# A change to a kernel

A Trainium2 kernel in raw Bass for eight cores. Each change is traced through the code before it is run; then its result is given, and at the end why.

## The inputs

From the reference program:

~~~python
kernel_name = 'mk_seq_postln_d1_jaxref_4096_993f40'
def setup_inputs(seed: int = 0):
    np.random.seed(seed)
    _w = jnp.asarray
    def _L0_attn_setup():
        import jax, jax.numpy as jnp
        import numpy as np
        import math
        HIDDEN = 4096
        N_HEADS = 32
        N_KV_HEADS = 8
        HEAD_DIM = HIDDEN // N_HEADS
        GROUPS = N_HEADS // N_KV_HEADS
        ROPE_THETA = 10000.0
        TOKEN_BUDGET = 128
        INIT_BUDGET = 128
        RECENT_BUDGET = 128
        CHUNK = 16
        B, S = (1, 2048)
        def _rotate_half(x):
            x1, x2 = jnp.split(x, 2, axis=-1)
            return jnp.concatenate([-x2, x1], axis=-1)
        def _rope(seq_len, dtype):
            inv_freq = 1.0 / ROPE_THETA ** (jnp.arange(0, HEAD_DIM, 2, dtype=jnp.float32) / HEAD_DIM)
            freqs = jnp.arange(seq_len, dtype=jnp.float32)[:, None] * inv_freq[None, :]
            emb = jnp.concatenate([freqs, freqs], axis=-1)
            return (jnp.cos(emb).astype(dtype), jnp.sin(emb).astype(dtype))
        key = jax.random.key(seed)
        ks = jax.random.split(key, 5)
        sc = 0.02
        return {'hidden_states': jax.random.normal(ks[0], (B, S, HIDDEN), dtype=jnp.float32), 'wq': jax.random.normal(ks[1], (N_HEADS * HEAD_DIM, HIDDEN), dtype=jnp.float32) * sc, 'wk': jax.random.normal(ks[2], (N_KV_HEADS * HEAD_DIM, HIDDEN), dtype=jnp.float32) * sc, 'wv': jax.random.normal(ks[3], (N_KV_HEADS * HEAD_DIM, HIDDEN), dtype=jnp.float32) * sc, 'wo': jax.random.normal(ks[4], (HIDDEN, N_HEADS * HEAD_DIM), dtype=jnp.float32) * sc}
    _L0_attn_in = _L0_attn_setup()
    def _L0_ffn_setup():
        import jax, jax.numpy as jnp
        import numpy as np
        BATCH, SEQ, D = (2, 2048, 4096)
        K, TOPK, RANK = (64, 16, 16)
        ALPHA = 32.0
        SCALING = ALPHA / RANK
        key = jax.random.key(seed)
        k1, k2, k3, k4 = jax.random.split(key, 4)
        x = jax.random.normal(k1, (BATCH, SEQ, D), dtype=jnp.float32)
        A = jax.random.normal(k2, (K, RANK, D), dtype=jnp.float32) * 0.02
        B = jax.random.normal(k3, (K, D, RANK), dtype=jnp.float32) * 0.02
        Wr = jax.random.normal(k4, (K, D), dtype=jnp.float32) * 0.02
        return {'x': x, 'A': A, 'B': B, 'Wr': Wr}
    _L0_ffn_in = _L0_ffn_setup()
    _d = {
        "L0_attn_hidden_states": _L0_attn_in["hidden_states"],
        "L0_attn_wq": _L0_attn_in["wq"],
        "L0_attn_wk": _L0_attn_in["wk"],
        "L0_attn_wv": _L0_attn_in["wv"],
        "L0_attn_wo": _L0_attn_in["wo"],
        "L0_ffn_A": _L0_ffn_in["A"],
        "L0_ffn_B": _L0_ffn_in["B"],
        "L0_ffn_Wr": _L0_ffn_in["Wr"],
    }
    _x0 = _d["L0_attn_hidden_states"]
    _d["L0_attn_hidden_states"] = jax.random.normal(jax.random.fold_in(jax.random.key(seed), 1), (4, 2048, 4096), dtype=_x0.dtype)
    del _x0
    return _d
~~~

## The kernel

This version passes the check below. Parts that the changes do not touch are left out, as marked.

~~~python
import numpy as np
import contextlib
import concourse.bass as bass
import concourse.mybir as mybir
from concourse.bass_utils import run_bass_kernel_spmd
F32 = mybir.dt.float32
BF16 = mybir.dt.bfloat16
AF = mybir.ActivationFunctionType
ALU = mybir.AluOpType
AX = mybir.AxisListType
NEG = -1e30
D = 4096
HD = 128
NH = 32
NKV = 8
S = 2048
NUNIT = 8
OWN = 1024
SCALE = 1.0 / float(np.sqrt(HD))
ORDER = [7, 0, 6, 1, 5, 2, 4, 3]
NSTEP = NH * NUNIT
def _unit(n):
    return ORDER[n % NUNIT]
def _halves(i):
    return [min(1024, 256 * (i + 1) - 1024 * a) for a in range(1 if i < 4 else 2)]
def _mids(i):
    if i == 0:
        return []
    return [(0, 2 * i)] if i <= 4 else [(0, 8), (8, 2 * i - 8)]
def _sums(counts):
    return [0] + np.cumsum(counts).tolist()
HALF = _sums([len(_halves(_unit(n))) for n in range(NSTEP)])
PIECE_STEP = [n for n in range(NSTEP) for w in _halves(_unit(n))]
MULT = _sums([len(_mids(_unit(n))) for n in range(NSTEP)])
MASKED = _sums([1 if _unit(n) else 0 for n in range(NSTEP)])
def _items(q):
    return [("K", 0)] + [("Q", 0)] * (q % 2) + [("K", 1)] + [("V", x) for x in range(4)]
ITEMS = [(q, kind, x) for q in range(4) for kind, x in _items(q)]
NFIRST = len(ITEMS)
FIRST_ROPES = [item for item in ITEMS if item[1] != "V"]
FIRST_BANK = {("K", 0): 0, ("K", 1): 1, ("Q", 0): 2, ("V", 0): 4, ("V", 1): 5, ("V", 2): 6, ("V", 3): 7}
def _jobs():
    jobs = []
    for g in range(NKV):
        if g > 1:
            jobs += [("K", g, q, 6 * g) for q in range(4)]
        if g > 0:
            jobs += [("V", g, q, 6 * g + 1) for q in range(4)]
        for x in range(4):
            if g or x:
                jobs += [("Q", 4 * g + x, hf, 6 * g + 2 + x) for hf in range(2)]
    return jobs
JOBS = _jobs()
ROPES = [len(FIRST_ROPES) + k for k in _sums([1 if kind != "V" else 0 for kind, g, x, b in JOBS])]
VALS = _sums([1 if kind == "V" else 0 for kind, g, x, b in JOBS])
NBLOCK = 48
RING = [b for b in range(4, NBLOCK) if b != 6]
BLOCK_END = {b: j for j, (kind, g, x, b) in enumerate(JOBS)}
Q_READY = {g: ROPES[j + 1] for j, (kind, g, x, b) in enumerate(JOBS) if kind == "Q" and x == 1}
Q_READY[0] = len(FIRST_ROPES)
PER_HEAD = [4, 3, 3, 3] + [4] * (NH - 4)
NEAR_LAST = [FIRST_ROPES.index((q, "K", 1)) for q in range(4)] + [
    ROPES[j] for j, (kind, g, x, b) in enumerate(JOBS) if kind == "K"]
def _near(kind, g, x):
    return x if g < 2 else 4 * (g - 1) + x
def _count(kind):
    return 128 if kind == "V" else 32
FEED_SHARE = {7: 5.0, 0: 1.7, 6: 4.2, 1: 2.5, 5: 3.8, 2: 2.9, 4: 3.4, 3: 3.3}
def _plan():
# ... lines 70 to 73 left out
    tail = False
    for n in range(NSTEP + 3):
        row = [0, 0]
        if n < NSTEP:
            jobs_here = PER_HEAD[n // NUNIT]
            for p in range(2):
                target += jobs_here * FEED_SHARE[_unit(n)] / total / 2
                while j < len(JOBS) and j + m / _count(JOBS[j][0]) < target - 1e-6:
                    if m == _count(JOBS[j][0]) // 2 and j > 0:
                        rots[j - 1] = (n, p)
                    m += 1
                    row[p] += 1
                    if m == _count(JOBS[j][0]):
                        ends[j] = (n, p)
                        j, m = j + 1, 0
                if j == len(JOBS) and not tail and ends[j - 1] < (n, p):
                    rots[j - 1] = (n, p)
                    row[p] += 1
                    tail = True
        feed.append(row)
    return feed, ends, rots
FEED, JOB_END, ROT_AT = _plan()
LAST_JOB = JOB_END[len(JOBS) - 1][0]
NSPILL = 28
PART_FROM = 243
def _part_plan():
    feed, ends = [[0, 0] for n in range(NSTEP + 3)], {}
    slots = range(PART_FROM, NSTEP)
    total = sum(FEED_SHARE[_unit(n)] for n in slots)
    target, done = 0.0, 0
    for n in slots:
        for p in range(2):
            target += FEED_SHARE[_unit(n)] / total / 2
            upto = min(NUNIT * NSPILL, int(round(target * NUNIT * NSPILL)))
            for k in range(done, upto):
                if k % NSPILL == NSPILL - 1:
                    ends[k // NSPILL] = (n, p)
            feed[n][p] = upto - done
            done = upto
    return feed, ends
PART_FEED, PART_END = _part_plan()
def _jobs_at(table, n, p, kinds):
    return [j for j in range(len(JOBS)) if table[j] == (n, p) and JOBS[j][0] in kinds]
def _transposes():
    order = [("x", u, g) for u in (0, 1) for g in range(4)]
    for u in range(NUNIT):
        order += [("x", u + 2, g) for g in range(4) if u + 2 < NUNIT]
        if u:
            order.append(("h", u - 1, 0))
    order.append(("h", NUNIT - 1, 0))
    return {key: k for k, key in enumerate(order)}
TT = _transposes()
class Tensors:
    pass
def _drams(nc):
    t = Tensors()
    din = lambda n, sh, dt=F32: nc.dram_tensor(n, sh, dt, kind="ExternalInput").ap()
    t.xo = din("xo", [OWN, D])
    t.xk = din("xk", [4, 128, 32 * 512])
    t.wall = din("wall", [NBLOCK, 128, 32 * 128])
    t.wop = din("wop", [32, 128, 8 * 512])
    t.ap = din("ap", [8, 128, 4 * 1024])
    t.wrp = din("wrp", [128, 32 * 64])
    t.bp = din("bp", [8, 128, D])
    t.ownp = din("ownp", [HD, 2, OWN])
    t.nearp = din("nearp", [4, HD, 2, 256])
    t.cneg0 = din("cneg0", [128, 128], BF16)
    t.cneg = din("cneg", [128, 128], BF16)
    t.tri = din("tri", [128, 128], BF16)
    t.initm = din("initm", [128, 128], BF16)
    t.ident = din("ident", [128, 128], BF16)
    t.rotPT = din("rotPT", [128, 128], BF16)
    t.y = nc.dram_tensor("y", [OWN, D], F32, kind="ExternalOutput").ap()
    t.oscr = nc.dram_tensor("oscr", [128, NUNIT, NH, 128], BF16, kind="Internal").ap()
    t.x1scr = nc.dram_tensor("x1scr", [OWN, D], F32, kind="Internal").ap()
    t.abscr = nc.dram_tensor("abscr", [16, 128, D], BF16, kind="Internal").ap()
    return t
def _allocate(nc, t):
    keep = contextlib.ExitStack()
    sb = lambda n, sh, dt: keep.enter_context(nc.sbuf_tensor(n, sh, dt))
    t.identb = sb("identb", [128, 128], BF16)
    with contextlib.ExitStack() as s:
        sb = lambda n, sh, dt: s.enter_context(nc.sbuf_tensor(n, sh, dt))
# ... lines 157 to 159 left out
        with contextlib.ExitStack() as a:
            a.enter_context(nc.sbuf_tensor("V0skip", [128, 16, 130], BF16))
            t.wq1b = a.enter_context(nc.sbuf_tensor("wq1b", [128, 16 * 128], BF16))
        t.V = [sb(f"V{j}", [128, 16, 130], BF16) for j in range(2)]
        t.Q = [sb(f"Q{j}", [128, OWN], BF16) for j in range(2)]
        with contextlib.ExitStack() as a:
            t.wq1a = a.enter_context(nc.sbuf_tensor("wq1a", [128, 16 * 128], BF16))
        t.Q += [sb("Q2", [128, OWN], BF16)]
        t.OT = sb("OT", [128, NUNIT, 128], BF16)
        t.tab = sb("tab", [HD, 2, 6, 256], F32)
        with contextlib.ExitStack() as a:
            t.wq0 = a.enter_context(nc.sbuf_tensor("wq0", [128, 32 * 128], BF16))
            t.wk1 = a.enter_context(nc.sbuf_tensor("wk1", [128, 32 * 128], BF16))
        t.E = [sb(f"E{j}", [128, 1024], BF16) for j in range(4)]
        t.PT = [sb(f"PT{j}", [128, 8, 128], BF16) for j in range(4)]
        t.Osb = [sb(f"Osb{j}", [128, OWN], BF16) for j in range(2)]
        t.kb = sb("kb", [128, 512], BF16)
        t.m1 = sb("m1", [128, 512], F32)
        t.cneg0b = sb("cneg0b", [128, 128], BF16)
        t.cnegb = sb("cnegb", [128, 128], BF16)
        t.trib = sb("trib", [128, 128], BF16)
        t.initb = sb("initb", [128, 128], BF16)
        t.rotb = sb("rotb", [128, 128], BF16)
        t.Cm = sb("Cm", [128, 128], F32)
        t.M01 = sb("M01", [128, 128], BF16)
        t.wm = sb("wm", [128, 128], BF16)
        t.t8 = sb("t8", [128, 8], F32)
        t.ngm = [sb(f"ngm{j}", [128, 1], F32) for j in range(2)]
        t.rz = [sb(f"rz{j}", [128, 1], F32) for j in range(2)]
    with contextlib.ExitStack() as s:
        t.pS = [s.enter_context(nc.psum_tensor(f"pS{j}", [128, 1024], F32)) for j in range(2)]
        t.pp = [s.enter_context(nc.psum_tensor(f"pp{j}", [128, 512], F32)) for j in range(2)]
        t.po = [s.enter_context(nc.psum_tensor(f"po{j}", [128, 512], F32)) for j in range(2)]
    with contextlib.ExitStack() as s:
        t.ps = [s.enter_context(nc.psum_tensor(f"ps{j}", [128, 512], F32)) for j in range(8)]
    with contextlib.ExitStack() as s:
        sb = lambda n, sh, dt: s.enter_context(nc.sbuf_tensor(n, sh, dt))
        with contextlib.ExitStack() as a:
            t.OTr = a.enter_context(nc.sbuf_tensor("OTr", [128, NUNIT, NH, 128], BF16))
        with contextlib.ExitStack() as a:
            t.A = [a.enter_context(nc.sbuf_tensor(f"A{j}", [128, 4 * 1024], BF16)) for j in range(8)]
        t.Y = [sb(f"Y{j}", [128, D], F32) for j in range(4)]
        with contextlib.ExitStack() as a:
            t.wo = [a.enter_context(nc.sbuf_tensor(f"wo{j}", [128, 8 * 512], BF16)) for j in range(4)]
        t.B = [sb(f"B{j}", [128, D], BF16) for j in range(4)]
        with contextlib.ExitStack() as a:
            t.part = [a.enter_context(nc.sbuf_tensor(f"part{j}", [128, 512], F32)) for j in range(NUNIT)]
        t.xz = [sb(f"xz{j}", [128, D], F32) for j in range(2)]
        t.z = [sb(f"z{j}", [128, D], BF16) for j in range(NUNIT)]
        t.hgT = [sb(f"hgT{j}", [128, 1024], BF16) for j in range(4)]
        t.wr = sb("wr", [128, 32 * 64], BF16)
        t.bns = sb("bns", [128, 8, 6], F32)
        t.mv = [sb(f"mv{j}", [128, 2], F32) for j in range(2)]
        t.sd = [sb(f"sd{j}", [128, 1], F32) for j in range(2)]
        t.eps = sb("eps", [128, 1], F32)
        t.rstd = [sb(f"rstd{j}", [128, 1], F32) for j in range(2)]
        t.nmr = [sb(f"nmr{j}", [128, 1], F32) for j in range(2)]
        t.R = sb("R", [128, 64], F32)
        t.rep = sb("rep", [128, 64], F32)
        t.t8a = sb("t8a", [128, 8], F32)
        t.t8b = sb("t8b", [128, 8], F32)
        t.ngmr = sb("ngmr", [128, 1], F32)
        t.ee = sb("ee", [128, 64], F32)
        t.g0 = sb("g0", [128, 64], F32)
        t.zg = sb("zg", [128, 1], F32)
        t.rzg = sb("rzg", [128, 1], F32)
        t.G = sb("G", [128, 64], F32)
    t.hg = [t.z[u][:, 0:1024] for u in range(NUNIT)]
    t.hT = [t.hgT[u][:] if u < 4 else t.z[u][:, 1024:2048] for u in range(NUNIT)]
    t.Bp = t.B + t.z[0:4]
    t.yb = [t.Y[u % 4] if u < 6 else t.xz[u % 2] for u in range(NUNIT)]
    with contextlib.ExitStack() as s:
        t.pb = [s.enter_context(nc.psum_tensor(f"pb{j}", [128, 512], F32)) for j in range(8)]
    with contextlib.ExitStack() as s:
        t.ptt = [s.enter_context(nc.psum_tensor(f"ptt{j}", [128, 1024], BF16)) for j in range(2)]
        with contextlib.ExitStack() as a:
            for j in range(2):
                a.enter_context(nc.psum_tensor(f"pskip{j}", [128, 512], F32))
            t.ph = [a.enter_context(nc.psum_tensor(f"ph{j}", [128, 1024], F32)) for j in range(2)]
    keep.close()
SEMS = (
    ["const", "bar", "ones", "cast"]
    + [f"w_in{j}{a}" for j in range(5) for a in "ab"] + [f"xk_in{j}" for j in range(32)] + ["st_mm", "v0_ev"]
    + ["p_mm", "kb_ok", "rot_mm", "m1_ok", "m2_ok", "rope_ok", "v_ev"]
    + ["s_mm", "cm_ok", "t8_ok", "ngm_ok", "m01_ok", "wm_ok", "exp_ok", "p_ok",
       "wn_ok", "n_ok", "pt_in0", "pt_in1", "pt_in2", "pt_in3", "near_in0", "near_in1", "av_mm", "rz_ok", "o_ev", "ot_tr", "o_out"]
    + [f"ot_in{u}" for u in range(NUNIT)] + ["wp_mm", "wp_ev", "xz_in0", "xz_in1", "wr_in"] + [f"wo_in{j}" for j in range(4)]
    + ["wo_mm", "pc_mm", "w7_mm", "zd_ok", "za_ok"]
    + ["res_ok", "bn_ok", "mv_ok", "eps_ok", "sd_ok", "rstd_ok", "nmr_ok", "x1b_ok", "x1f_ok", "x1_out", "tt_mm", "tt_ev"]
    + [f"a_in{j}" for j in range(8)] + [f"b_in{j}" for j in range(8)] + ["r_mm", "a_mm"]
    + ["rcp_ok", "ga_ok", "gn_ok", "gr_ok", "gb_ok", "ge_ok", "g0_ok", "gz_ok", "g_ok", "hg_ok"]
    + ["b_mm", "zz_ok", "y_ok"] + [f"y_in{j}" for j in range(6)] + [f"y_out{j}" for j in range(4)]
)
CONST_DMAS = 7
def _arrive(eng, s, stage):
    eng.nop().then_inc(s["bar"], 1)
    eng.wait_ge(s["bar"], 5 * stage)
def pe_rotate(te, t, s, r, bank):
    te.wait_ge(s["kb_ok"], r + 1)
    te.matmul(bank[:], t.rotb[:], t.kb[:], start=True, stop=True).then_inc(s["rot_mm"], 1)
def _own(t, x, ch):
    return t.X[:, 2 * x:2 * x + 2, ch, :].rearrange("p a (b c) -> p a b c", c=256)[:, :, :, 128:256]
def pe_start(te, t, s):
    for q in range(4):
        for k in range(8):
            te.wait_ge(s[f"xk_in{8 * q + k}"], 16)
            for kind, x in _items(q):
                bank = t.ps[FIRST_BANK[kind, x]]
                w = {("K", 0): t.wb[0], ("K", 1): t.wk1, ("Q", 0): t.wq0}.get((kind, x), t.wb[1])
                sem = {("K", 0): "w_in0", ("K", 1): "w_in3", ("Q", 0): "w_in2"}.get((kind, x), "w_in1")
                if k % 4 == 0 and x < 2 and q < 2:
                    te.wait_ge(s[sem + "ab"[k // 4]], 16)
                if k == 0 and kind == "V" and q > 0:
                    te.wait_ge(s["v0_ev"], 4 * (q - 1) + x + 1)
# ... lines 274 to 287 left out
                if k == 7:
                    ins.then_inc(s["st_mm"], 1)
        for r, item in enumerate(FIRST_ROPES):
            if item[0] == q:
                pe_rotate(te, t, s, r, t.ps[FIRST_BANK[item[1:]]])
def pe_projection(te, t, s):
    for j, (kind, g, x, blk) in enumerate(JOBS):
        bank = t.pp[j % 2]
        place = RING.index(blk) if blk != 3 else 0
# ... lines 297 to 303 left out
        for m in range(_count(kind)):
# ... lines 305 to 322 left out
            yield
    pe_rotate(te, t, s, ROPES[len(JOBS) - 1], t.pp[(len(JOBS) - 1) % 2])
    yield
def pe_partial(te, t, s):
    for u in range(NUNIT):
        bank = t.pp[(len(JOBS) + u) % 2]
        te.wait_ge(s[f"ot_in{u}"], 16)
        if u < 2:
            te.wait_ge(s["rope_ok"], ROPES[len(JOBS) - 1 + u])
        else:
            te.wait_ge(s["wp_ev"], u - 1)
        for hh in range(NSPILL):
# ... lines 335 to 342 left out
            yield
def pe_scores(te, t, s, n):
    i, h = _unit(n), n // NUNIT
    q = t.Q[h % 3][:, i * 128:(i + 1) * 128]
    kk = t.K[(h // 4) % 2]
    if n % NUNIT == 0:
        te.wait_ge(s["rope_ok"], Q_READY[h])
    for a, width in enumerate(_halves(i)):
        k = HALF[n] + a
        ps = t.pS[k % 2]
        last = a == len(_halves(i)) - 1
        if k >= 2:
            te.wait_ge(s["exp_ok"], k - 1)
        for c in range(0, width, 512):
            wd = min(512, width - c)
            ins = te.matmul(ps[:, c:c + wd], q, kk[:, a * 1024 + c:a * 1024 + c + wd],
                            start=True, stop=True)
        if a == 0:
            ins = te.matmul(ps[:, 0:128], t.identb[:], t.cneg0b[:], start=False, stop=True, skip_group_check=True)
        if last:
            ins = te.matmul(ps[:, width - 128:width], t.identb[:], t.cnegb[:], start=False, stop=True,
                            skip_group_check=True)
        ins.then_inc(s["s_mm"], 1)
def pe_output(te, t, s, n):
    i, h = _unit(n), n // NUNIT
    if n % 32 == 0 and n > 0:
        te.wait_ge(s["v_ev"], 4 * (h // 4))
        te.wait_ge(s["ones"], 2)
    if n > 1:
        te.wait_ge(s["o_ev"], n - 1)
    for kt in range(2 * (i + 1)):
        k = HALF[n] + kt // 8
        if kt % 8 == 0:
            te.wait_ge(s[f"pt_in{k % 4}"], 16 * (k // 4 + 1))
        ins = te.matmul(t.po[n % 2][:, 0:129], t.PT[k % 4][:, kt % 8, :],
                        t.V[(h // 4) % 2][:, kt, 0:129], start=(kt == 0), stop=(kt == 2 * i + 1))
    ins.then_inc(s["av_mm"], 1)
def pe_program(te, t, s):
    te.wait_ge(s["const"], 16 * CONST_DMAS)
    te.wait_ge(s["ones"], 1)
    pe_start(te, t, s)
    te.wait_ge(s["v0_ev"], 16)
    feed = pe_projection(te, t, s)
    part = pe_partial(te, t, s)
    for n in range(NSTEP + 3):
        if n < NSTEP:
            pe_scores(te, t, s, n)
        for m in range(FEED[n][0]):
            next(feed)
        for m in range(PART_FEED[n][0]):
            next(part)
        for m in range(FEED[n][1]):
            next(feed)
        for m in range(PART_FEED[n][1]):
            next(part)
        if 2 <= n < NSTEP + 2:
            pe_output(te, t, s, n - 2)
    _arrive(te, s, 1)
    for dt in range(7):
        for hh in range(NSPILL if dt == 0 else 0, NH):
            if hh % 8 == 0:
                te.wait_ge(s[f"wo_in{hh // 8}"], 16 * (dt + 1))
            for u in range(NUNIT):
                if hh == 0 and dt == 1:
                    te.wait_ge(s["zd_ok"], u + 1)
                if hh == 0 and dt > 1 and u % 2 == 0:
                    te.wait_ge(s["zd_ok"], 8 + 4 * (dt - 2) + u // 2 + 1)
                if hh == 0 and dt > 1 and u % 2 == 1:
                    te.wait_ge(s["za_ok"], 4 * (dt - 2) + u // 2 + 1)
                ins = te.matmul(t.pb[u][:], t.OTr[:, u, hh, :], t.wo[hh // 8][:, (hh % 8) * 512:(hh % 8 + 1) * 512],
                                start=(hh == (NSPILL if dt == 0 else 0)), stop=(hh == 31))
                if hh == 31:
                    ins.then_inc(s["wo_mm"], 1)
            if hh % 8 == 7 and hh < 31:
                ins.then_inc(s["pc_mm"], 1)
    for u in range(NUNIT):
        te.wait_ge(s["zd_ok" if u % 2 == 0 else "za_ok"], (28 if u % 2 == 0 else 20) + u // 2 + 1)
        for hh in range(NH):
            if u == 0 and hh % 8 == 0:
                te.wait_ge(s[f"wo_in{hh // 8}"], 16 * 8)
            ins = te.matmul(t.pb[u][:], t.OTr[:, u, hh, :], t.wo[hh // 8][:, (hh % 8) * 512:(hh % 8 + 1) * 512],
                            start=(hh == 0), stop=(hh == 31))
            if hh % 8 == 7 and u in (5, 7):
                if hh == 31:
# ... lines 427 to 476 left out
def pe_bank(te, t, s, use):
    if use < 2:
        te.wait_ge(s["za_ok"], 24 + use + 1)
    else:
        te.wait_ge(s["tt_ev"], use - 1)
    return t.ptt[use % 2]
def pe_x1t(te, t, s, u, g):
    te.wait_ge(s["x1b_ok"], u + 1)
    bank = pe_bank(te, t, s, TT["x", u, g])
    for k in range(8):
        ins = te.transpose(bank[:, k * 128:(k + 1) * 128], t.z[u][:, (8 * g + k) * 128:(8 * g + k + 1) * 128],
                           t.identb[:])
    ins.then_inc(s["tt_mm"], 1)
def pe_ht(te, t, s, u):
    te.wait_ge(s["hg_ok"], u + 1)
    bank = pe_bank(te, t, s, TT["h", u, 0])
    for k in range(8):
        ins = te.transpose(bank[:, k * 128:(k + 1) * 128], t.hg[u][:, k * 128:(k + 1) * 128], t.identb[:])
    ins.then_inc(s["tt_mm"], 1)
def _table(t, trig, kind, g, x):
    if kind == "Q":
        return t.tab[:, trig, 2 + 2 * x:4 + 2 * x, :].rearrange("p a b -> p (a b)")
    near = _near(kind, g, x) % 2
    both = t.tab[:, trig, near:3 + x:2 + x - near, :]
    return both.rearrange("p k (b c) -> p b k c", c=128)
def _tiles(kind, a):
    return a if kind == "Q" else a.rearrange("p (b k c) -> p b k c", k=2, c=128)
def dve_rope(v, t, s, r, kind, g, x, bank, early):
    out = t.K[g % 2][:, x * 512:(x + 1) * 512] if kind == "K" else t.Q[g % 3][:, x * 512:(x + 1) * 512]
# ... lines 506 to 519 left out
    if kind == "K" and g >= 2 and x == 0:
        v.wait_ge(s["s_mm"], HALF[32 * (g - 1)])
    if kind == "Q" and g >= 3:
        v.wait_ge(s["s_mm"], HALF[8 * (g - 2)])
    v.tensor_tensor(out, bank[:], t.m1[:], ALU.add).then_inc(s["rope_ok"], 1)
def dve_choose(v, t, s, n):
    i = _unit(n)
    nch = 16 * (i + 1)
    for a, width in enumerate(_halves(i)):
        v.wait_ge(s["s_mm"], HALF[n] + a + 1)
        v.tensor_reduce(t.Cm[:, a * 64:a * 64 + width // 16],
                        t.pS[(HALF[n] + a) % 2][:, 0:width].rearrange("p (c k) -> p c k", k=16),
                        AX.X, ALU.max).then_inc(s["cm_ok"], 1)
    v.wait_ge(s["cm_ok"], HALF[n + 1])
    v.max(out=t.t8[:], in_=t.Cm[:, 0:nch]).then_inc(s["t8_ok"], 1)
    v.wait_ge(s["t8_ok"], n + 1)
    if n >= 2:
        v.wait_ge(s["exp_ok"], HALF[n - 1])
    v.tensor_scalar(t.ngm[n % 2][:], t.t8[:, 0:1], -SCALE, None, ALU.mult).then_inc(s["ngm_ok"], 1)
    if i:
        if MASKED[n]:
            v.wait_ge(s["wm_ok"], MASKED[n])
        v.scalar_tensor_tensor(t.M01[:, 0:nch], t.Cm[:, 0:nch], t.t8[:, 7:8], t.initb[:, 0:nch],
                               ALU.is_ge, ALU.max).then_inc(s["m01_ok"], 1)
def dve_inverse(v, t, s, n):
    v.wait_ge(s["av_mm"], n + 1)
    if n > 1:
        v.wait_ge(s["o_ev"], n - 1)
    v.reciprocal(t.rz[n % 2][:], t.po[n % 2][:, 128:129]).then_inc(s["rz_ok"], 1)
def dve_mask(v, t, s, n):
    i = _unit(n)
    v.wait_ge(s["m01_ok"], MASKED[n + 1])
    for kt0, nt in _mids(i):
        v.wait_ge(s["exp_ok"], HALF[n] + 1 if kt0 + nt <= 8 else HALF[n + 1])
        e = t.E[(HALF[n] + kt0 // 8) % 4]
        part = e[:, 0:nt * 128].rearrange("p (c k) -> p c k", k=16)
        v.tensor_tensor(part, part, t.M01[:, kt0 * 8:(kt0 + nt) * 8].to_broadcast([128, nt * 8, 16]),
                        ALU.mult).then_inc(s["p_ok"], 1)
def dve_program(v, t, s):
    v.memset(t.V[0][:, :, 128:129], 1.0).then_inc(s["ones"], 1)
    v.wait_ge(s["const"], 16 * CONST_DMAS)
    for r, (q, kind, x) in enumerate(FIRST_ROPES):
        dve_rope(v, t, s, r, kind, x if kind == "K" else 0, q if kind == "K" else q // 2,
                 t.ps[FIRST_BANK[kind, x]], True)
    for n in range(NSTEP + 3):
        if n < NSTEP:
            dve_choose(v, t, s, n)
        for j in _jobs_at(ROT_AT, n, 0, "KQ"):
            dve_rope(v, t, s, ROPES[j], *JOBS[j][0:3], t.pp[j % 2], False)
        if 3 <= n < NSTEP + 3:
            dve_inverse(v, t, s, n - 3)
        if n < NSTEP and _unit(n):
            dve_mask(v, t, s, n)
        if n == 8:
            v.wait_ge(s["p_mm"], 2)
            v.memset(t.V[1][:, :, 128:129], 1.0).then_inc(s["ones"], 1)
        for j in _jobs_at(ROT_AT, n, 1, "KQ"):
            dve_rope(v, t, s, ROPES[j], *JOBS[j][0:3], t.pp[j % 2], False)
    v.wait_ge(s["o_ev"], NSTEP)
    _arrive(v, s, 1)
    v.memset(t.eps[:], 1e-5).then_inc(s["eps_ok"], 1)
# ... lines 581 to 596 left out
def dve_stats(v, t, s, k):
    v.wait_ge(s["bn_ok"], 8 * (k + 1))
    v.bn_aggr(t.mv[k % 2][:], t.bns[:].rearrange("p a b -> p (a b)")).then_inc(s["mv_ok"], 1)
    v.wait_ge(s["sd_ok"], k + 1)
    v.reciprocal(t.rstd[k % 2][:], t.sd[k % 2][:]).then_inc(s["rstd_ok"], 1)
    v.wait_ge(s["rstd_ok"], k + 1)
    v.tensor_scalar(t.nmr[k % 2][:], t.mv[k % 2][:, 0:1], t.rstd[k % 2][:, 0:1], -1.0,
                    ALU.mult, ALU.mult).then_inc(s["nmr_ok"], 1)
# ... lines 605 to 617 left out
def dve_gates(v, t, s, u):
# ... lines 619 to 631 left out
    v.wait_ge(s["g0_ok"], u + 1)
    v.reciprocal(t.rzg[:], t.zg[:]).then_inc(s["gz_ok"], 1)
    v.wait_ge(s["gz_ok"], u + 1)
    v.tensor_scalar(t.G[:], t.g0[:], t.rzg[:, 0:1], 2.0, ALU.mult, ALU.mult).then_inc(s["g_ok"], 1)
# ... lines 636 to 654 left out
    if u < 2:
        v.wait_ge(s["x1f_ok"], 7 + u)
    else:
        v.wait_ge(s["y_ok"], u - 1)
    dve_stats(v, t, s, NUNIT + u)
def act_projected(sc, t, s, j):
    kind, g, x, blk = JOBS[j]
    sc.wait_ge(s["p_mm"], j + 1)
    if kind == "V":
        if g >= 2 and x == 0:
            sc.wait_ge(s["av_mm"], 32 * (g - 1))
        sc.copy(t.V[g % 2][:, 4 * x:4 * x + 4, 0:128],
                t.pp[j % 2][:].rearrange("p (b c) -> p b c", c=128)).then_inc(s["v_ev"], 1)
    else:
        act_half(sc, t, s, ROPES[j], t.pp[j % 2])
def act_half(sc, t, s, r, bank):
    if r:
        sc.wait_ge(s["rot_mm"], r)
        sc.wait_ge(s["m1_ok"], r)
    sc.copy(t.kb[:], bank[:]).then_inc(s["kb_ok"], 1)
def act_partial(sc, t, s, u):
    sc.wait_ge(s["wp_mm"], u + 1)
    sc.copy(t.part[u][:], t.pp[(len(JOBS) + u) % 2][:]).then_inc(s["wp_ev"], 1)
def act_exp(sc, t, s, n):
    i = _unit(n)
    sc.wait_ge(s["ngm_ok"], n + 1)
    for b, width in enumerate(_halves(i)):
        k = HALF[n] + b
        if k >= 4:
            sc.wait_ge(s[f"pt_in{k % 4}"], 16 * (k // 4))
        sc.activation(t.E[k % 4][:, 0:width], t.pS[k % 2][:, 0:width], AF.Exp,
                      bias=t.ngm[n % 2][:, 0:1], scale=SCALE).then_inc(s["exp_ok"], 1)
def act_output(sc, t, s, n):
    i, hh = _unit(n), n // NUNIT
    sc.wait_ge(s["rz_ok"], n + 1)
    if n % 8 == 0 and hh > 1:
        sc.wait_ge(s["ot_tr"], 16 * (hh - 1))
    sc.activation(t.Osb[hh % 2][:, i * 128:(i + 1) * 128], t.po[n % 2][:, 0:128], AF.Copy,
                  scale=t.rz[n % 2][:, 0:1]).then_inc(s["o_ev"], 1)
def act_program(sc, t, s):
    for k, (q, kind, x) in enumerate(ITEMS):
        sc.wait_ge(s["st_mm"], k + 1)
        if kind == "V":
            sc.copy(t.V[0][:, 4 * q + x, 0:128], t.ps[FIRST_BANK[kind, x]][:, 0:128]).then_inc(s["v0_ev"], 1)
        else:
            act_half(sc, t, s, FIRST_ROPES.index((q, kind, x)), t.ps[FIRST_BANK[kind, x]])
    for n in range(NSTEP + 3):
        for j in _jobs_at(JOB_END, n, 0, "KVQ"):
            act_projected(sc, t, s, j)
        for u in [u for u in range(NUNIT) if PART_END[u] == (n, 0)]:
            act_partial(sc, t, s, u)
        if n < NSTEP:
            act_exp(sc, t, s, n)
        if 3 <= n < NSTEP + 3:
            act_output(sc, t, s, n - 3)
        for j in _jobs_at(JOB_END, n, 1, "KVQ"):
            act_projected(sc, t, s, j)
        for u in [u for u in range(NUNIT) if PART_END[u] == (n, 1)]:
            act_partial(sc, t, s, u)
    sc.wait_ge(s["o_ev"], NSTEP)
    _arrive(sc, s, 1)
    for dt in range(1, 7):
        for u in range(1, NUNIT, 2):
            sc.wait_ge(s["wo_mm"], 8 * dt + u + 1)
            sc.copy(t.z[u][:, dt * 512:(dt + 1) * 512], t.pb[u][:]).then_inc(s["za_ok"], 1)
    sc.wait_ge(s["eps_ok"], 1)
    for u in range(3):
        act_last(sc, t, s, u)
    act_norm_b(sc, t, s, 0)
    act_norm_f(sc, t, s, 0)
    act_last(sc, t, s, 3)
    act_norm_b(sc, t, s, 1)
    act_norm_f(sc, t, s, 1)
    act_last(sc, t, s, 4)
    for g in range(4):
        act_x1t(sc, t, s, 0, g)
    act_last(sc, t, s, 5)
    act_last(sc, t, s, 6)
    act_norm_b(sc, t, s, 2)
    act_norm_f(sc, t, s, 2)
    for g in range(4):
        act_x1t(sc, t, s, 1, g)
# ... lines 737 to 759 left out
def act_last(sc, t, s, u):
    sc.wait_ge(s["w7_mm"], u + 1)
    sc.copy(t.z[u][:, 7 * 512:8 * 512], t.pb[u][:]).then_inc(s["za_ok"], 1)
def act_sd(sc, t, s, k):
    sc.wait_ge(s["mv_ok"], k + 1)
    sc.activation(t.sd[k % 2][:], t.mv[k % 2][:, 1:2], AF.Sqrt, bias=t.eps[:, 0:1]).then_inc(s["sd_ok"], 1)
def act_norm_b(sc, t, s, u):
    act_sd(sc, t, s, u)
    sc.wait_ge(s["nmr_ok"], u + 1)
    sc.activation(t.z[u][:], t.xz[u % 2][:], AF.Identity, bias=t.nmr[u % 2][:, 0:1],
                  scale=t.rstd[u % 2][:, 0:1]).then_inc(s["x1b_ok"], 1)
def act_norm_f(sc, t, s, u):
    sc.wait_ge(s["x1b_ok"], u + 1)
    sc.activation(t.xz[u % 2][:], t.xz[u % 2][:], AF.Identity, bias=t.nmr[u % 2][:, 0:1],
                  scale=t.rstd[u % 2][:, 0:1]).then_inc(s["x1f_ok"], 1)
def act_x1t(sc, t, s, u, g):
    use = TT["x", u, g]
    sc.wait_ge(s["tt_mm"], use + 1)
    sc.copy(t.z[u][:, g * 1024:(g + 1) * 1024], t.ptt[use % 2][:]).then_inc(s["tt_ev"], 1)
def act_ht(sc, t, s, u):
    use = TT["h", u, 0]
    sc.wait_ge(s["tt_mm"], use + 1)
    sc.copy(t.hT[u], t.ptt[use % 2][:]).then_inc(s["tt_ev"], 1)
def pool_half(gp, t, s, blk, dst, sem, a):
    gp.dma_start(out=dst, in_=t.wall[blk, :, a * 2048:(a + 1) * 2048]).then_inc(s[f"w_in{sem}" + "ab"[a]], 16)
def pool_quarter(gp, t, s, place, a):
    blk = RING[place]
    if place >= 2:
        gp.wait_ge(s["p_mm"], BLOCK_END[RING[place - 2]] + 1)
    else:
        gp.wait_ge(s["st_mm"], NFIRST)
    gp.dma_start(out=t.wb[place % 2][:, a * 1024:(a + 1) * 1024],
                 in_=t.wall[blk, :, a * 1024:(a + 1) * 1024]).then_inc(s[f"w_in{place % 2}" + "ab"[a // 2]], 16)
def pool_x(gp, t, s, tq, ks):
    for k in ks:
        gp.dma_start(out=t.X[:, tq, 4 * k:4 * k + 4, :],
                     in_=t.xk[tq, :, 2048 * k:2048 * (k + 1)]).then_inc(s[f"xk_in{8 * tq + k}"], 16)
def pool_near(gp, t, s, n):
    i = _unit(n)
    gp.wait_ge(s["m01_ok"], MASKED[n + 1])
    if MASKED[n]:
        gp.wait_ge(s["n_ok"], MASKED[n])
    gp.tensor_tensor(t.wm[:].rearrange("p (c k) -> p c k", k=16), t.trib[:].rearrange("p (c k) -> p c k", k=16),
                     t.M01[:, 16 * i:16 * i + 8].to_broadcast([128, 8, 16]), ALU.add).then_inc(s["wm_ok"], 1)
    gp.wait_ge(s["wm_ok"], MASKED[n + 1])
    gp.tensor_scalar(t.wm[:], t.wm[:], 1.0, None, ALU.min).then_inc(s["wn_ok"], 1)
    gp.wait_ge(s["wn_ok"], MASKED[n + 1])
    gp.wait_ge(s["exp_ok"], HALF[n + 1])
    at = 256 * i % 1024
    near = t.E[(HALF[n] + i // 4) % 4][:, at:at + 128]
    gp.tensor_tensor(near, near, t.wm[:], ALU.mult).then_inc(s["n_ok"], 1)
def pool_m1(gp, t, s, j):
    kind, g, x, blk = JOBS[j]
    r = ROPES[j]
    gp.wait_ge(s["kb_ok"], r + 1)
    if r:
        gp.wait_ge(s["rope_ok"], r)
    if kind == "K":
        load = _near(kind, g, x)
        gp.wait_ge(s[f"near_in{load % 2}"], 16 * (load // 2 + 1))
    gp.tensor_tensor(_tiles(kind, t.m1[:]), _tiles(kind, t.kb[:]), _table(t, 0, kind, g, x),
                     ALU.mult).then_inc(s["m1_ok"], 1)
def pool_program(gp, t, s):
# ... lines 823 to 835 left out
    gp.wait_ge(s["const"], 16 * CONST_DMAS)
    for n in range(NSTEP + 3):
        for place in range(len(RING)):
            free = JOB_END[BLOCK_END[RING[place - 2]]][0] + 1 if place >= 2 else 0
            if free <= n < free + 4:
                pool_quarter(gp, t, s, place, n - free)
        if n in range(LAST_JOB + 1, LAST_JOB + 9, 2):
            gp.wait_ge(s["p_mm"], len(JOBS))
            pool_wo(gp, t, s, (n - LAST_JOB - 1) // 2)
        if n >= 8 and n % 3 == 2 and (n - 8) // 3 < 64:
            k, c = (n - 8) // 12, (n - 8) // 3 % 4
            src = t.ap[k] if k < 8 else t.bp[k - 8]
            gp.dma_start(out=t.abscr[k, 32 * c:32 * c + 32], in_=src[32 * c:32 * c + 32]).then_inc(s["cast"], 16)
        if n < NSTEP and _unit(n):
            pool_near(gp, t, s, n)
        for j in [j for p in range(2) for j in _jobs_at(JOB_END, n, p, "KQ")]:
            pool_m1(gp, t, s, j)
    _arrive(gp, s, 1)
    gp.dma_start(out=t.wr[:], in_=t.wrp).then_inc(s["wr_in"], 16)
    for k in range(4, 32):
        dt, q = (k - 4) // 4, k % 4
        if q < 3:
            gp.wait_ge(s["pc_mm"], 3 * dt + q + 1)
        else:
            gp.wait_ge(s["wo_mm"], 8 * (dt + 1))
        pool_wo(gp, t, s, k)
    _arrive(gp, s, 2)
def pool_wo(gp, t, s, k):
    gp.dma_start(out=t.wo[k % 4][:], in_=t.wop[k]).then_inc(s[f"wo_in{k % 4}"], 16)
def sp_program(sp, t, s):
    for dst, src in ((t.identb, t.ident), (t.rotb, t.rotPT), (t.cneg0b, t.cneg0), (t.cnegb, t.cneg), (t.trib, t.tri),
                     (t.initb, t.initm)):
        sp.dma_start(out=dst[:], in_=src).then_inc(s["const"], 16)
    sp.dma_start(out=t.tab[:, :, 2:6, :], in_=t.ownp.rearrange("p a (q c) -> p a q c", c=256)).then_inc(s["const"], 16)
    for load in range(6):
        sp_near(sp, t, s, load)
    for n in range(NSTEP + 3):
        if n % 8 == 2 and n >= 10:
            sp_head(sp, t, s, n // 8 - 1)
        if n < NSTEP:
            for b in range(len(_halves(_unit(n)))):
                sp_weights(sp, t, s, n, b)
        for load in range(6, len(NEAR_LAST)):
            if n == 1 + max(ROT_AT[j][0] for j in range(len(JOBS)) if ROPES[j] == NEAR_LAST[load - 2]
                            and JOBS[j][0] == "K"):
                sp_near(sp, t, s, load)
        if n % 8 == 2 and 10 <= n < 8 * NSPILL + 10:
            hh = n // 8 - 1
            sp.wait_ge(s["ot_tr"], 16 * (hh + 1))
            sp.dma_start(out=t.oscr[:, :, hh, :], in_=t.OT[:]).then_inc(s["o_out"], 16)
        if n == LAST_JOB + 4:
            sp.wait_ge(s["o_out"], 16 * NSPILL)
            sp.wait_ge(s["p_mm"], len(JOBS))
        if n in range(LAST_JOB + 4, LAST_JOB + 20, 2):
            u = (n - LAST_JOB - 4) // 2
            sp.dma_start(out=t.OTr[:, u, 0:NSPILL, :], in_=t.oscr[:, u, 0:NSPILL, :]).then_inc(s[f"ot_in{u}"], 16)
    sp.wait_ge(s["ot_tr"], 16 * NH)
    _arrive(sp, s, 1)
    for u in (1, 0):
        if u == 0:
            sp.wait_ge(s["zd_ok"], 8)
        sp.dma_start(out=t.xz[u][:], in_=t.xo[u * 128:(u + 1) * 128, :]).then_inc(s[f"xz_in{u}"], 16)
    sp.wait_ge(s["cast"], 16 * 64)
    for u in range(NUNIT):
        sp.wait_ge(s["w7_mm"], u + 1)
        sp.dma_start(out=t.A[u][:], in_=t.abscr[u]).then_inc(s[f"a_in{u}"], 16)
        if u == 2:
            sp_x1(sp, t, s, 0)
# ... lines 904 to 927 left out
def sp_weights(sp, t, s, n, b):
    i = _unit(n)
    k = HALF[n] + b
    tiles = _halves(i)[b] // 128
    if i == 0:
        sp.wait_ge(s["exp_ok"], HALF[n + 1])
    else:
        sp.wait_ge(s["p_ok"], MULT[n] + 1 if b == 0 else MULT[n + 1])
        if b == len(_halves(i)) - 1:
            sp.wait_ge(s["n_ok"], MASKED[n + 1])
    if k >= 4:
        sp.wait_ge(s["av_mm"], PIECE_STEP[k - 4] + 1)
    sp.dma_start_transpose(out=t.PT[k % 4][:, 0:tiles, :],
                           in_=t.E[k % 4][:, 0:128 * tiles]).then_inc(s[f"pt_in{k % 4}"], 16)
def sp_near(sp, t, s, load):
    if load >= 2:
        sp.wait_ge(s["rope_ok"], NEAR_LAST[load - 2] + 1)
    sp.dma_start(out=t.tab[:, :, load % 2, :], in_=t.nearp[load % 4]).then_inc(s[f"near_in{load % 2}"], 16)
def sp_head(sp, t, s, hh):
    sp.wait_ge(s["o_ev"], 8 * (hh + 1))
    if hh >= NSPILL:
        sp.wait_ge(s["p_mm"], len(JOBS))
        sp.dma_start_transpose(out=t.OTr[:, :, hh, :], in_=t.Osb[hh % 2][:]).then_inc(s["ot_tr"], 16)
    else:
        if hh:
            sp.wait_ge(s["o_out"], 16 * hh)
        sp.dma_start_transpose(out=t.OT[:], in_=t.Osb[hh % 2][:]).then_inc(s["ot_tr"], 16)
def sp_x1(sp, t, s, u):
    sp.wait_ge(s["x1f_ok"], u + 1)
    sp.dma_start(out=t.x1scr[u * 128:(u + 1) * 128, :], in_=t.xz[u % 2][:]).then_inc(s["x1_out"], 16)
    sp.wait_ge(s["x1_out"], 16 * (u + 1))
    sp.dma_start(out=t.xz[u % 2][:], in_=t.xo[(u + 2) * 128:(u + 3) * 128, :]).then_inc(s[f"xz_in{u % 2}"], 16)
def sp_b(sp, t, s, k):
    sp.wait_ge(s["tt_mm"], TT["h", k - 4, 0] + 1)
    sp.dma_start(out=t.Bp[k][:], in_=t.abscr[8 + k]).then_inc(s[f"b_in{k}"], 16)
def sp_resid(sp, t, s, u):
    sp.dma_start(out=t.yb[u][:], in_=t.x1scr[u * 128:(u + 1) * 128, :]).then_inc(s[f"y_in{u}"], 16)
def build(nc):
    t = _drams(nc)
    _allocate(nc, t)
    with contextlib.ExitStack() as es:
        s = {name: es.enter_context(nc.semaphore(name)) for name in SEMS}
        with nc.Block() as block:
            block.tensor(lambda te: pe_program(te, t, s))
            block.vector(lambda v: dve_program(v, t, s))
            block.scalar(lambda sc: act_program(sc, t, s))
            block.gpsimd(lambda gp: pool_program(gp, t, s))
            block.sync(lambda sp: sp_program(sp, t, s))
def _weight_blocks(wq, wk, wv):
    blocks = []
    for g in range(NKV):
        blocks += [wk[g * 128:(g + 1) * 128], wv[g * 128:(g + 1) * 128]]
        blocks += [wq[(4 * g + x) * 128:(4 * g + x + 1) * 128] for x in range(4)]
    a = np.stack(blocks).reshape(NBLOCK, 128, 32, 128)
    return np.ascontiguousarray(a.transpose(0, 3, 2, 1)).reshape(NBLOCK, 128, 32 * 128)
def host_inputs(inputs):
    import ml_dtypes
# ... lines 985 to 1007 left out
    for c in range(8):
# ... lines 1009 to 1020 left out
        initm[:, (8 if par == 0 else 0):(16 if par == 0 else 8)] = 1.0
        in_maps.append({
            "xo": np.ascontiguousarray(xb[rows]), "xk": xk, "wall": wall, "wop": wop,
            "ap": ap, "wrp": wrp, "bp": bp,
# ... lines 1025 to 1030 left out
        })
        metas.append((b, rows))
    return in_maps, metas
_CACHE = {}
def get_nc():
    if "nc" not in _CACHE:
        nc = bass.Bass("TRN2", target_bir_lowering=False)
        build(nc)
        _CACHE["nc"] = nc
    return _CACHE["nc"]
def kernel(**inputs):
    nc = get_nc()
    in_maps, metas = host_inputs(inputs)
    res = run_bass_kernel_spmd(nc, in_maps, core_ids=list(range(8)))
    out = np.zeros((4, S, D), np.float32)
    for c in range(8):
        b, rows = metas[c]
        out[b, rows] = np.asarray(res.results[c]["y"], dtype=np.float32)
    return out
~~~

## The check

Each version is built for the chip and then run in the instruction-level simulator with its race detector on. The run must end, and the outputs must be finite and agree with the reference within bounds. A version can fail by a data race, a semaphore race, a deadlock, NaN or inf, wrong values, a read of memory that it has not written, or a refusal by the build. The simulator fills memory that was never written with NaN and refuses most reads of bytes that still belong to an earlier tile.

## Change 1, to the kernel above

~~~diff
--- before.py
+++ after.py
@@ -125,6 +125,20 @@
 TT = _transposes()
 class Tensors:
     pass
+def _by_pe(n):
+    return _unit(n) < 4 or n >= LAST_JOB + 2
+def _piece_counts():
+    dma, pe, by = [], [], [0, 0, 0, 0]
+    done = 0
+    for k, n in enumerate(PIECE_STEP):
+        if _by_pe(n):
+            done += 1
+        else:
+            by[k % 4] += 1
+        dma.append(by[k % 4])
+        pe.append(done)
+    return dma, pe
+BY_DMA, BY_PE = _piece_counts()
 def _drams(nc):
     t = Tensors()
     din = lambda n, sh, dt=F32: nc.dram_tensor(n, sh, dt, kind="ExternalInput").ap()
@@ -189,7 +203,9 @@
     with contextlib.ExitStack() as s:
         t.pS = [s.enter_context(nc.psum_tensor(f"pS{j}", [128, 1024], F32)) for j in range(2)]
         t.pp = [s.enter_context(nc.psum_tensor(f"pp{j}", [128, 512], F32)) for j in range(2)]
-        t.po = [s.enter_context(nc.psum_tensor(f"po{j}", [128, 512], F32)) for j in range(2)]
+        t.pt = s.enter_context(nc.psum_tensor("pt", [128, 1024], BF16))
+        po = s.enter_context(nc.psum_tensor("po", [128, 512], F32))
+        t.po = [po[:, 256 * j:256 * j + 256] for j in range(2)]
     with contextlib.ExitStack() as s:
         t.ps = [s.enter_context(nc.psum_tensor(f"ps{j}", [128, 512], F32)) for j in range(8)]
     with contextlib.ExitStack() as s:
@@ -242,7 +258,7 @@
     + [f"w_in{j}{a}" for j in range(5) for a in "ab"] + [f"xk_in{j}" for j in range(32)] + ["st_mm", "v0_ev"]
     + ["p_mm", "kb_ok", "rot_mm", "m1_ok", "m2_ok", "rope_ok", "v_ev"]
     + ["s_mm", "cm_ok", "t8_ok", "ngm_ok", "m01_ok", "wm_ok", "exp_ok", "p_ok",
-       "wn_ok", "n_ok", "pt_in0", "pt_in1", "pt_in2", "pt_in3", "near_in0", "near_in1", "av_mm", "rz_ok", "o_ev", "ot_tr", "o_out"]
+       "wn_ok", "n_ok", "pt_in0", "pt_in1", "pt_in2", "pt_in3", "t_mm", "pt_ev", "near_in0", "near_in1", "av_mm", "rz_ok", "o_ev", "ot_tr", "o_out"]
     + [f"ot_in{u}" for u in range(NUNIT)] + ["wp_mm", "wp_ev", "xz_in0", "xz_in1", "wr_in"] + [f"wo_in{j}" for j in range(4)]
     + ["wo_mm", "pc_mm", "w7_mm", "zd_ok", "za_ok"]
     + ["res_ok", "bn_ok", "mv_ok", "eps_ok", "sd_ok", "rstd_ok", "nmr_ok", "x1b_ok", "x1f_ok", "x1_out", "tt_mm", "tt_ev"]
@@ -372,11 +388,27 @@
         te.wait_ge(s["o_ev"], n - 1)
     for kt in range(2 * (i + 1)):
         k = HALF[n] + kt // 8
-        if kt % 8 == 0:
-            te.wait_ge(s[f"pt_in{k % 4}"], 16 * (k // 4 + 1))
+        if kt % 8 == 0 and _by_pe(n):
+            te.wait_ge(s["pt_ev"], BY_PE[k])
+        if kt % 8 == 0 and not _by_pe(n):
+            te.wait_ge(s[f"pt_in{k % 4}"], 16 * BY_DMA[k])
         ins = te.matmul(t.po[n % 2][:, 0:129], t.PT[k % 4][:, kt % 8, :],
                         t.V[(h // 4) % 2][:, kt, 0:129], start=(kt == 0), stop=(kt == 2 * i + 1))
     ins.then_inc(s["av_mm"], 1)
+def pe_weights(te, t, s, n, b):
+    i = _unit(n)
+    k = HALF[n] + b
+    if i == 0:
+        te.wait_ge(s["exp_ok"], HALF[n + 1])
+    else:
+        te.wait_ge(s["p_ok"], MULT[n] + 1 if b == 0 else MULT[n + 1])
+        if b == len(_halves(i)) - 1:
+            te.wait_ge(s["n_ok"], MASKED[n + 1])
+    if BY_PE[k] > 1:
+        te.wait_ge(s["pt_ev"], BY_PE[k] - 1)
+    for kt in range(_halves(i)[b] // 128):
+        ins = te.transpose(t.pt[:, kt * 128:(kt + 1) * 128], t.E[k % 4][:, kt * 128:(kt + 1) * 128], t.identb[:])
+    ins.then_inc(s["t_mm"], 1)
 def pe_program(te, t, s):
     te.wait_ge(s["const"], 16 * CONST_DMAS)
     te.wait_ge(s["ones"], 1)
@@ -391,10 +423,14 @@
             next(feed)
         for m in range(PART_FEED[n][0]):
             next(part)
+        if 1 <= n <= NSTEP and _by_pe(n - 1):
+            pe_weights(te, t, s, n - 1, 0)
         for m in range(FEED[n][1]):
             next(feed)
         for m in range(PART_FEED[n][1]):
             next(part)
+        if 1 <= n <= NSTEP and _by_pe(n - 1) and len(_halves(_unit(n - 1))) == 2:
+            pe_weights(te, t, s, n - 1, 1)
         if 2 <= n < NSTEP + 2:
             pe_output(te, t, s, n - 2)
     _arrive(te, s, 1)
@@ -680,10 +716,20 @@
     sc.wait_ge(s["ngm_ok"], n + 1)
     for b, width in enumerate(_halves(i)):
         k = HALF[n] + b
-        if k >= 4:
-            sc.wait_ge(s[f"pt_in{k % 4}"], 16 * (k // 4))
+        if k >= 4 and _by_pe(PIECE_STEP[k - 4]):
+            sc.wait_ge(s["t_mm"], BY_PE[k - 4])
+        if k >= 4 and not _by_pe(PIECE_STEP[k - 4]):
+            sc.wait_ge(s[f"pt_in{k % 4}"], 16 * BY_DMA[k - 4])
         sc.activation(t.E[k % 4][:, 0:width], t.pS[k % 2][:, 0:width], AF.Exp,
                       bias=t.ngm[n % 2][:, 0:1], scale=SCALE).then_inc(s["exp_ok"], 1)
+def act_weights(sc, t, s, n, b):
+    k = HALF[n] + b
+    tiles = _halves(_unit(n))[b] // 128
+    sc.wait_ge(s["t_mm"], BY_PE[k])
+    if k >= 4:
+        sc.wait_ge(s["av_mm"], PIECE_STEP[k - 4] + 1)
+    sc.copy(t.PT[k % 4][:, 0:tiles, :],
+            t.pt[:, 0:tiles * 128].rearrange("p (k q) -> p k q", q=128)).then_inc(s["pt_ev"], 1)
 def act_output(sc, t, s, n):
     i, hh = _unit(n), n // NUNIT
     sc.wait_ge(s["rz_ok"], n + 1)
@@ -705,6 +751,9 @@
             act_partial(sc, t, s, u)
         if n < NSTEP:
             act_exp(sc, t, s, n)
+        if 1 <= n <= NSTEP and _by_pe(n - 1):
+            for b in range(len(_halves(_unit(n - 1)))):
+                act_weights(sc, t, s, n - 1, b)
         if 3 <= n < NSTEP + 3:
             act_output(sc, t, s, n - 3)
         for j in _jobs_at(JOB_END, n, 1, "KVQ"):
@@ -872,7 +921,7 @@
     for n in range(NSTEP + 3):
         if n % 8 == 2 and n >= 10:
             sp_head(sp, t, s, n // 8 - 1)
-        if n < NSTEP:
+        if n < NSTEP and not _by_pe(n):
             for b in range(len(_halves(_unit(n)))):
                 sp_weights(sp, t, s, n, b)
         for load in range(6, len(NEAR_LAST)):
~~~

### Trace

1. The diff, hunk by hunk.
- `_by_pe`, `_piece_counts`, `BY_DMA`, `BY_PE`: host tables indexed by piece.
- `_allocate`: `t.pt` is a new [128,1024] BF16 PSUM tensor. The two `po` tensors become one [128,512] F32 tensor cut into two 256-column halves.
- `SEMS`: `t_mm` and `pt_ev` are added.
- `pe_output`: waits on `pt_ev` or `pt_in` by kind of piece.
- `pe_weights`: new; PE transposes `E[k%4]` into `pt`.
- `pe_program`: calls to `pe_weights(n-1, b)`.
- `act_exp`: the wait that frees `E` is split by kind.
- `act_weights`: new; ACT copies `pt` into `PT[k%4]`.
- `act_program`: calls it after `act_exp`.
- `sp_program`: `sp_weights` only for the other steps.

2. Tables. `ORDER` gives pieces per step 2,1,2,1,2,1,2,1, so `PIECE_STEP` begins 0,0,1,2,2,3,4,4,5. Units 0 to 3 (odd n) go by PE, so `BY_PE` begins 0,0,1,1,1,2. `BY_DMA` is counted per slot: k=0 slot 0 gives 1, k=1 slot 1 gives 1, k=2 (PE) slot 2 gives 0, k=3 slot 3 gives 1, k=4 slot 0 gives 2. `sp_weights` increments `pt_in{k%4}` by 16 exactly on the pieces counted. The counts agree. `LAST_JOB` is defined above `_by_pe`.

3. PSUM space. `pS` takes 2 x 4 KiB, banks 0 to 3; `pp` takes banks 4 and 5; `pt` is 1024 x 2 = 2 KiB, bank 6; `po` is 2 KiB, bank 7. Eight banks, so it fits. Bank 7 now holds both `t.po[0]` (columns 0-255) and `t.po[1]` (columns 256-511). Previously they sat in banks 6 and 7.

4. Operands. `te.transpose` of a bf16 `E` block with `identb` into bf16 `pt` keeps the input dtype, at unit step and even length. ACT reads bf16 from PSUM and writes SBUF, which is legal. `identb` arrives under `const`.

5. Is `pt` protected? Piece k by PE is written after `te.wait_ge(s["pt_ev"], BY_PE[k] - 1)`, so the preceding copy is over; ACT reads after `t_mm >= BY_PE[k]`. First use: bank 6 was `ps[6]`, whose copies end before `te.wait_ge(s["v0_ev"], 16)`. Closed.

6. Are `E` and `PT` protected? For n=1 (unit 0) `pe_weights` waits `exp_ok >= HALF[2] = 3`. For n=3 (unit 1) it waits `p_ok` and `n_ok`, covering the mask and the near tile. `act_exp` for k=6 looks back at k-4=2, a PE piece, and waits `t_mm >= 1`. For k=7, k-4=3 is a DMA piece, and it waits `pt_in3 >= 16`. `act_weights` overwrites `PT[k%4]` only after `av_mm >= PIECE_STEP[k-4] + 1`. `pe_output` reads after `pt_ev >= BY_PE[k]`. Closed by those lines.

7. Does anything wait in a circle? At PE trip n, `pe_weights(n-1, 0)` needs `p_ok`, `n_ok` and `exp_ok` of step n-1, made at trip n-1 of DVE, Pool and ACT. Late on, with two PE pieces, `pe_weights(n-1, 1)` needs the copy of piece 0, made at ACT trip n after `act_exp(n)`. That exp needs `ngm_ok` n+1, hence `pe_scores(n)`, issued earlier in the same PE trip. Its `t_mm` wait concerns step n-2 or n-3, at PE trip n-1 or before. `act_weights(n-1, 1)` looks back at most to step n-3, whose `pe_output` is at PE trip n-1; that needs `o_ev >= n-4`, given at ACT trip n-2. No cycle in the printed lines; the bodies of `pe_projection` and `pe_partial` are partly left out.

8. Now bank 7. The reads are `v.reciprocal(t.rz[n % 2][:], t.po[n % 2][:, 128:129])` after `av_mm >= n+1`, and the ACT copy of `t.po[n % 2][:, 0:128]` after `rz_ok >= n+1`. The writer is `pe_output`, guarded by `if n > 1: te.wait_ge(s["o_ev"], n - 1)`. Question: may PE write step n+1 while step n is being read?
For PE output 5 the wait is `o_ev >= 4`, so outputs 0 to 3 are evacuated. Output 4 need not be. Output 5 writes columns 256-384 of bank 7; output 4 is read at columns 0-128 of bank 7.
With separate banks this guard was the right one for two slots. It is unchanged, though both slots now lie in one bank.

9. Does another wait order them? Output 4 ends in PE trip 6. PE trip 7 then runs `pe_scores(7)`, feed, `pe_weights(6, ...)` only if `_by_pe(6)` (unit 4, no at that n), and `pe_output(5)`.
- `pe_scores(7)` waits `exp_ok` for earlier pieces: k = HALF[7] = 10, so `exp_ok >= 9`, pieces 0 to 8, which end with step 5. ACT issues those at trip 5.
- `pe_output(5)`, unit 2, a PE piece, waits `pt_ev >= BY_PE[8] = 3`: `act_weights(5, 0)` at ACT trip 6.
- `act_output(4)` is issued at ACT trip 7, after `act_exp(7)` and its weights.
- `dve_inverse(4)` is at DVE trip 7, after `dve_choose(7)`.
All the waits of PE name events of trip 6 or earlier, so neither read of output 4 precedes them. The feed's waits concern projection banks and come only at some trips, partly in left-out lines; they do not name `rz_ok` or `o_ev`. In the reverse direction the readers wait only `av_mm >= 5`, which does not hold off output 5.

10. Late steps. For n at or beyond `LAST_JOB + 2`, PE trip m runs `pe_weights(m-1, 1)`, which may wait on a copy made at ACT trip m; that copy still comes before `act_output(m-3)` in ACT's order. So output m-2 is again unordered with the reading of output m-3.

11. Does the difference in columns save it? The Trainium skill's page on PSUM says that a TensorE write and a ScalarE or VectorE read of one bank and quadrant at the same time is a collision even at disjoint columns, with no arbitration, and that guarding must be by bank. All 128 partitions are used on both sides, so every quadrant is shared.

12. Does `start=True` on one half damage the other? It clears bits over bank 7, not data; the other half's group has already stopped, since PE runs groups in order. No wrong sum comes from that.

13. `pS` and `pp` keep their banks and guards. SP loses the transposes of PE steps together with their `p_ok`, `n_ok` and `av_mm` waits; those reappear in `pe_weights` and `act_weights`.

14. Forecast: the transpose handoff holds, but PE's output of step n+1 and the DVE/ACT reads of step n meet in bank 7 with nothing between them. This recurs at nearly every step, from output 1 on. A PSUM bank conflict should be reported first; the remaining doubt is whether the detector judges by bank or by bytes.

Verdict before the run: it fails with a data race (chance of passing: 14 in 100).

### Result

The version failed with a data race.

~~~text
PsumBankConflict: PSUM bank conflict (core 0): DVE READ(po) and the earlier PE WRITE(po) both use PSUM bank 7, partitions 0-31, and nothing orders them: the earlier instruction is PE instruction #945 and engine DVE is only synchronized with PE instructions through #932.
Prior Instruction I-1084 :  PE Matmult out=[dt.float32@po_set+256:[[512, 128], [1, 129]]] in=[dt.bfloat16@V0_set+130:[[2080, 128], [1, 129]], dt.bfloat16@PT2_set+128:[[1024, 128], [1, 128]]] start_tensor_calc=False stop_tensor_calc=True tile_size=(128, 128) tile_position=(0, 0)  update:S[av_mm]++1
Current Instruction I-17480 : DVE Reciprocal out=[dt.float32@rz0_set:[[1, 128], [1, 1]]] in=[dt.float32@po_set+128:[[512, 128], [1, 1]]]  update:S[rz_ok]++1
~~~

## Trying a fix

Step 8 found this fault: in PsumBankConflict, PE's #945 (`po_set+256`, `PT2_set`) is output 1, and DVE's Reciprocal (`po_set+128`, `rz0_set`) reads output 0, synchronized only through PE #932. Both share bank 7. `pe_output` must await the previous output's evacuation, since `pt` fills bank 6.

~~~diff
--- before.py
+++ after.py
@@ -385,6 +385,6 @@
         te.wait_ge(s["v_ev"], 4 * (h // 4))
         te.wait_ge(s["ones"], 2)
-    if n > 1:
-        te.wait_ge(s["o_ev"], n - 1)
+    if n > 0:
+        te.wait_ge(s["o_ev"], n)
     for kt in range(2 * (i + 1)):
         k = HALF[n] + kt // 8
~~~

`o_ev >= n` follows ACT's read of output n-1, which follows DVE's through `rz_ok`, so writes and reads of bank 7 alternate. The new risk is a circle: PE trip n now awaits `act_output(n-3)` of ACT trip n. That needs scores, feed and transposes issued earlier in that PE trip, and an output from trip n-1. V copies waiting on `av_mm` likely come many steps later. Left-out feed waits remain the doubt. Chance of passing: 87 in 100.

The patched version passed the check.

The pass confirms that the added wait removes the conflict in bank 7 and that the loop still ends; the patched version was not run on a chip. It cures the fault and keeps PE's transposes. It gives up the overlap of PE's output n with the reads of output n-1, which the two halves of `po` were to allow. The forecast's remark on the V copies rested partly on left-out lines of `_plan`.

## Why change 1 failed

The rule is from the Trainium skill's page on PSUM: two engines must be ordered per bank and 32-partition quadrant, whatever the columns. Before the change, `po0` and `po1` were separate banks, so a guard looking two steps back sufficed. That page measured TensorE writes colliding with reads at disjoint columns too, with errors and wrong data, so a run on a chip would go wrong if the accesses overlap (not run).

The trace in hindsight. The forecast was right. Steps 8 and 9 decided it, and step 11 gave the rule. Step 9 is false where it says "k = HALF[7] = 10, so `exp_ok >= 9`, pieces 0 to 8, which end with step 5": HALF[7] is 11, the wait is `exp_ok >= 10`, and piece 9 belongs to step 6, issued at ACT trip 6. Its conclusion stands, since that is still before `act_output(4)` at trip 7. Its words "after `act_exp(7)` and its weights" are false as well: ACT trip 7 calls no `act_weights`, because step 6 goes by DMA, and step 7's weights are copied at trip 8; this changes nothing in the argument. Step 9 also set aside feed waits partly in left-out lines. The result settles step 14's doubt: the detector judges by bank and partitions, not bytes. No second fault showed once the patched version ran.

To carry over. When a change packs two alternating PSUM slots into one bank on shared 32-partition quadrants, check that the writer's wait covers the readers of the other slot as well: the Trainium skill asks for ordering by bank and quadrant, so disjoint columns do not help.
